# A change to a kernel

A Trainium2 kernel in Tile for eight cores. Each change is traced through the code before it is run; then its result is given, and at the end why.

## The inputs

From the reference program:

~~~python
kernel_name = 'mk_seq_preln_d2_jaxref_r8_c6674a'
~~~

The reference program's inputs, by name, type and shape, before any split over the cores:

~~~text
L0_attn_x: bfloat16 [32, 256, 128]
L0_attn_Wkqv: bfloat16 [16, 128, 264]
L0_attn_bkqv: bfloat16 [16, 264]
L0_attn_Wp: bfloat16 [128, 128]
L0_attn_bp: bfloat16 [128]
L0_ffn_gate_w: bfloat16 [16, 128]
L0_ffn_e_bias: bfloat16 [16]
L0_ffn_gate_proj: bfloat16 [16, 64, 128]
L0_ffn_up_proj: bfloat16 [16, 64, 128]
L0_ffn_down_proj: bfloat16 [16, 128, 64]
L0_ffn_shared_gate_w: bfloat16 [64, 128]
L0_ffn_shared_up_w: bfloat16 [64, 128]
L0_ffn_shared_down_w: bfloat16 [128, 64]
L1_attn_wq: bfloat16 [128, 128]
L1_attn_wk: bfloat16 [128, 128]
L1_attn_wv: bfloat16 [128, 128]
L1_attn_wo: bfloat16 [128, 128]
L1_ffn_w1: bfloat16 [128, 512]
L1_ffn_b1: bfloat16 [512]
L1_ffn_w2: bfloat16 [512, 128]
L1_ffn_b2: bfloat16 [128]
~~~

## The kernel

This version passes the check below. Parts that the changes do not touch are left out, as marked.

~~~python
import math
from concourse import mybir
import concourse.bass as bass
dt = mybir.dt
A = mybir.AluOpType
AF = mybir.ActivationFunctionType
AX = mybir.AxisListType
BF = dt.bfloat16
F32 = dt.float32
NB = 4
NT = 2
H = 16
def input_shard_spec():
    return {"L0_attn_x": (("core_a", "core_b", "hbm"), None, None)}
def kernel(tc, ins, outs):
    nc = tc.nc
    V, S, G, T = nc.vector, nc.scalar, nc.gpsimd, nc.tensor
    out = outs[0]
    from contextlib import ExitStack
    with ExitStack() as es:
        es.enter_context(nc.allow_low_precision(reason="bf16 operands"))
        wp = es.enter_context(tc.sbuf_pool(name="w", bufs=1))
        sb = es.enter_context(tc.sbuf_pool(name="sb", bufs=2))
        ps = es.enter_context(tc.psum_pool(name="ps", bufs=1))
        def big(name="big"):
            return ps.tile([128, 1024], F32, name=name, tag="big", bufs=2)
        def qs(name="qs", dtype=F32):
            return ps.tile([128, 512 if dtype == F32 else 1024], dtype, name=name, tag="qs", bufs=2)
        def sm(name="sm", dtype=F32):
            return ps.tile([128, 512 if dtype == F32 else 1024], dtype, name=name, tag="sm", bufs=1)
        def acc(name="acc"):
            return ps.tile([128, 512], F32, name=name, tag="acc", bufs=1)
        nc.scalar.preload_act_table_set("exp_and_others")
        x0 = wp.tile([128, NB, NT, 128], BF, name="x0")
        xin = ins["L0_attn_x"].rearrange("b (p t) d -> p b t d", t=NT)
        wkqv = sb.tile([128, H, 264], BF, name="wkqv", tag="hp", bufs=2)
# ... lines 37 to 39 left out
        bq = wp.tile([16, 264], BF, name="bq")
# ... lines 41 to 45 left out
        bvr = wp.tile([1, 144], BF, name="bvr")
# ... lines 47 to 49 left out
        wpj = wp.tile([128, 128], BF, name="wpj")
        nc.sync.dma_start(out=wpj[:], in_=ins["L0_attn_Wp"][:, :])
        bpr = wp.tile([1, 128], BF, name="bpr")
        nc.sync.dma_start(out=bpr[:], in_=ins["L0_attn_bp"][:].unsqueeze(0))
        gwn = wp.tile([16, 128], BF, name="gwn")
        nc.sync.dma_start(out=gwn[:], in_=ins["L0_ffn_gate_w"][:, :])
        b1r = wp.tile([1, 512], BF, name="b1r")
        nc.sync.dma_start(out=b1r[:], in_=ins["L1_ffn_b1"][:].unsqueeze(0))
        ebr = wp.tile([128, 16], BF, name="ebr")
        nc.sync.dma_start(out=ebr[:], in_=ins["L0_ffn_e_bias"][:].unsqueeze(0).to_broadcast([128, 16]))
        gpn = sb.tile([128, 8, 128], BF, name="gpn", tag="zc", bufs=5)
        nc.sync.dma_start(out=gpn[:], in_=ins["L0_ffn_gate_proj"].rearrange("(a e) i h -> (e i) a h", e=2))
        upn = sb.tile([128, 8, 128], BF, name="upn", tag="zc", bufs=5)
        nc.sync.dma_start(out=upn[:], in_=ins["L0_ffn_up_proj"].rearrange("(a e) i h -> (e i) a h", e=2))
        dpn = sb.tile([128, 16, 64], BF, name="dpn", tag="zc", bufs=5)
        nc.sync.dma_start(out=dpn[:], in_=ins["L0_ffn_down_proj"].rearrange("e h i -> h e i"))
        sgu = wp.tile([128, 128], BF, name="sgu")
        nc.sync.dma_start(out=sgu[0:64], in_=ins["L0_ffn_shared_gate_w"][:, :])
        nc.sync.dma_start(out=sgu[64:128], in_=ins["L0_ffn_shared_up_w"][:, :])
        sdn = wp.tile([128, 64], BF, name="sdn")
        nc.sync.dma_start(out=sdn[:], in_=ins["L0_ffn_shared_down_w"][:, :])
        wl1 = wp.tile([128, 4, 128], BF, name="wl1")
        for i, n in enumerate(("wq", "wk", "wv", "wo")):
            nc.sync.dma_start(out=wl1[:, i], in_=ins["L1_attn_" + n][:, :])
        w1 = wp.tile([128, 512], BF, name="w1")
        nc.sync.dma_start(out=w1[:], in_=ins["L1_ffn_w1"][:, :])
        w2 = wp.tile([128, 4, 128], BF, name="w2")
        nc.sync.dma_start(out=w2[:], in_=ins["L1_ffn_w2"].rearrange("(c p) d -> p c d", p=128))
        b2r = wp.tile([1, 128], BF, name="b2r")
        nc.sync.dma_start(out=b2r[:], in_=ins["L1_ffn_b2"][:].unsqueeze(0))
        ident = wp.tile([128, 128], BF, name="ident")
# ... lines 81 to 83 left out
        ones = wp.tile([1, 256], BF, name="ones")
        G.memset(ones[:], 1.0)
        mhalf = wp.tile([128, 2], F32, name="mhalf")
        G.memset(mhalf[:], -0.5)
        epsb = wp.tile([128, 1], F32, name="epsb")
        V.memset(epsb[:], 1e-5)
        warm = wp.tile([128, 512], BF, name="warm")
# ... lines 91 to 96 left out
        def act_last(i):
            lastact[0] = i
        def after(f, kind):
            if kind not in fence:
                fence[kind] = lastact[0]
            if fence[kind] is None:
                return f()
            with tc.issue_after(fence[kind].ins):
                return f()
        def ln_stats(xt, b0, nb):
            st = sb.tile([128, nb, NT, 6], F32, name="st", bufs=4)
            mv = sb.tile([128, nb, NT, 2], F32, name="mv", bufs=4)
            for b in range(nb):
                for t in range(NT):
                    V.bn_stats(st[:, b, t], xt[:, b0 + b, t])
            for b in range(nb):
                for t in range(NT):
                    V.bn_aggr(mv[:, b, t], st[:, b, t])
            return mv
        def rstd_act(rs, var):
            after(lambda: S.activation(rs, var, AF.Sqrt, bias=epsb[:]), "sqrt")
            V.reciprocal(rs, rs)
        def rstd_pool(mv):
            rs = sb.tile([128, NT], F32, name="rs", bufs=4)
            V.tensor_scalar(rs[:], mv[:, 0, :, 1], 1e-5, None, A.add)
            G.tensor_tensor(rs[:], rs[:], mhalf[:], A.pow)
            return rs
        def ln_apply(xt, b, mv, rs, xT, neng, ceng, pt, natural=False):
            xh = sb.tile([128, NT, 128], BF, name="xh", bufs=3)
            if neng in ("act", "mix"):
                nb_ = sb.tile([128, NT], F32, name="nb_", bufs=3)
                V.scalar_tensor_tensor(nb_[:], mv[:, :, 0], -1.0, rs, A.mult, A.mult)
            for t in range(NT):
                if neng == "act" or (neng == "mix" and t):
                    S.activation(xh[:, t], xt[:, b, t], AF.Identity, bias=nb_[:, t:t + 1], scale=rs[:, t:t + 1])
                else:
                    (V if neng == "mix" else neng).tensor_scalar(xh[:, t], xt[:, b, t], mv[:, t, 0:1], rs[:, t:t + 1], A.subtract, A.mult)
            for t in range(NT):
                T.transpose(pt[:, 128 * t:128 * t + 128], xh[:, t], ident[:])
            dst, src = xT[:, 256 * b:256 * b + 256], pt[:, 0:256]
            if natural:
                dst, src = dst.rearrange("p (i t) -> p t i", t=NT), src.rearrange("p (t i) -> p t i", t=NT)
            (S.copy if ceng == "act" else V.tensor_copy)(dst, src)
        def layernorm_T(xt, b, xT, neng=None, ceng="dve"):
            mv = ln_stats(xt, b, 1)
            if ceng == "act":
                rs = sb.tile([128, NT], F32, name="rs", bufs=4)
                rstd_act(rs[:], mv[:, 0, :, 1])
            else:
                rs = rstd_pool(mv)
            ln_apply(xt, b, mv[:, 0], rs[:], xT, neng or V, ceng, sm("pt", BF))
        x1T = wp.tile([128, 1024], BF, name="x1T")
        for b0 in (0, 2):
            mv = ln_stats(x0, b0, 2)
            rs = sb.tile([128, 2, NT], F32, name="rs0")
            V.tensor_scalar(rs[:], mv[:, :, :, 1], 1e-5, None, A.add)
            powi = G.tensor_tensor(rs[:], rs[:], mhalf[:].unsqueeze(2).to_broadcast([128, 2, NT]), A.pow)
            for b in (b0, b0 + 1):
                ln_apply(x0, b, mv[:, b - b0], rs[:, b - b0], x1T, V, "act", qs("pt0", BF), natural=True)
        mh = wp.tile([128, H, 128], BF, name="mh")
        qb = wp.tile([128, H], F32, name="qb")
        bqT = wp.tile([128, H], BF, name="bqT")
# ... lines 159 to 161 left out
        def prep_m(g):
            pw = big("pw")
            pwb = pw[:].bitcast(BF)
            for j in range(4):
# ... lines 166 to 168 left out
            wT = sb.tile([128, 4, 2, 128], BF, name="wT", tag="sq", bufs=2)
            wTg = wT[:].rearrange("p a s d -> p (a s d)")
            V.tensor_copy(wTg, pwb[:, 0:1024])
            pm = big("pm")
            for j in range(4):
                h = 4 * g + j
# ... lines 175 to 180 left out
        wv0 = wp.tile([128, 144], BF, name="wv0")
        def prep_v():
            V.tensor_copy(wv0[:, 0:128].rearrange("p (h e) -> p h e", e=8), wkqv[:, :, 256:264])
            V.tensor_copy(wv0[:, 128:144], qb[:])
        ebl = wp.tile([128, NB, NT, H], F32, name="ebl")
        rsum = wp.tile([128, NB * NT], F32, name="rsum")
        va = wp.tile([128, NB, NT, H, 9], BF, name="va")
        lrec = wp.tile([128, NB, NT, H], F32, name="lrec")
        x1 = wp.tile([128, NB, NT, 128], F32, name="x1")
        x2T = wp.tile([128, 1024], BF, name="x2T")
        scale = 1.0 / math.sqrt(128.0)
        def l0_v(b, safe=False):
            pv = qs("pv")
            p3 = pv[:, 0:288].rearrange("p (t c) -> p t c", t=NT)
            for t in range(NT):
                tok = slice(256 * b + 128 * t, 256 * b + 128 * t + 128)
                T.matmul(p3[:, t], lhsT=x1T[:, tok], rhs=wv0[:], start=True, stop=False)
                T.matmul(p3[:, t], lhsT=ones[:, 0:128], rhs=bvr[:], start=False, stop=True)
            pvv = p3[:, :, 0:128].rearrange("p t (h e) -> p t h e", e=8)
            if safe:
                V.tensor_copy(va[:, b, :, :, 0:8], pvv)
                G.memset(va[:, b, :, :, 8:9], 1.0)
            else:
                S.activation(ebl[:, b], p3[:, :, 128:144], AF.Exp, scale=scale)
                V.tensor_tensor(va[:, b, :, :, 0:8], pvv, ebl[:, b].unsqueeze(3).to_broadcast([128, NT, H, 8]), A.mult)
                G.tensor_copy(va[:, b, :, :, 8:9], ebl[:, b].unsqueeze(3))
        qTs = {}
        def l0_q(b, g, safe=False):
            if g == 0:
                qTs[b] = sb.tile([128, H, 256], BF, name="qT", tag="qT", bufs=2)
            qT = qTs[b]
            for k in range(2):
                h0 = 4 * g + 2 * k
                pq = qs("pq")
                for j in range(2):
                    T.matmul(pq[:, 256 * j:256 * j + 256], lhsT=mh[:, h0 + j], rhs=x1T[:, 256 * b:256 * b + 256])
                if safe:
                    V.tensor_tensor(qT[:, h0:h0 + 2], pq[:].rearrange("p (j n) -> p j n", j=2),
                                    qb[:, h0:h0 + 2].unsqueeze(2).to_broadcast([128, 2, 256]), A.add)
                else:
                    (S.copy if g % 2 == 1 and k == 1 else V.tensor_copy)(qT[:, h0:h0 + 2].rearrange("p j n -> p (j n)"), pq[:])
        def l0_attention(b, hook=None):
            qT = qTs[b]
            p0 = sb.tile([128, H, 256], BF, name="p0", tag="hp", bufs=2)
            p1 = sb.tile([128, H, 128], BF, name="p1", tag="zc", bufs=5)
            po = acc("po")
            exp = lambda f: f()
            def av(hs):
                for h in hs:
                    T.matmul(po[:, 9 * h:9 * h + 9], lhsT=p0[:, h, 0:128], rhs=va[:, b, 0, h], start=(h == 0), stop=False)
                    o = 144 + 9 * h
                    T.matmul(po[:, o:o + 9], lhsT=p0[:, h, 128:256], rhs=va[:, b, 0, h], start=False, stop=False)
                    T.matmul(po[:, o:o + 9], lhsT=p1[:, h], rhs=va[:, b, 1, h], start=False, stop=(h == H - 1))
            for g in range(4):
                pS = big("pS")
                for k in range(2):
                    h0 = 4 * g + 2 * k
                    T.matmul(pS[:, 512 * k:512 * k + 512], lhsT=x1T[:, 256 * b:256 * b + 128], rhs=qT[:, h0:h0 + 2, :])
                act_last(exp(lambda: S.activation(p0[:, 4 * g:4 * g + 4].rearrange("p a n -> p (a n)"), pS[:], AF.Exp, scale=scale)))
                G.affine_select(p0[:, 4 * g:4 * g + 4, 0:128], p0[:, 4 * g:4 * g + 4, 0:128],
                                pattern=[[0, 4], [1, 128]], compare_op=A.is_ge, fill=0.0, base=0, channel_multiplier=-1)
                if g % 2 == 1:
                    h0 = 4 * (g - 1)
                    pS = big("pS1")
                    for k in range(2):
                        T.matmul(pS[:, 512 * k:512 * k + 512], lhsT=x1T[:, 256 * b + 128:256 * b + 256],
                                 rhs=qT[:, h0 + 4 * k:h0 + 4 * k + 4, 128:256])
                    act_last(exp(lambda: S.activation(p1[:, h0:h0 + 8].rearrange("p a n -> p (a n)"), pS[:], AF.Exp, scale=scale)))
                    G.affine_select(p1[:, h0:h0 + 8], p1[:, h0:h0 + 8],
                                    pattern=[[0, 8], [1, 128]], compare_op=A.is_ge, fill=0.0, base=0, channel_multiplier=-1)
                if hook is not None:
                    hook(g)
                if b + 1 < NB:
                    if g == 2:
                        l0_v(b + 1)
                    l0_q(b + 1, g)
                if g == 2:
                    av(range(0, 8))
            av(range(8, 16))
            l0_finish(b, po)
        def l0_finish(b, po):
            po4 = po[:, 0:288].rearrange("p (a e) -> p a e", e=9)
            lr = lrec[:, b].rearrange("p t h -> p (t h)")
            V.reciprocal(lr, po4[:, :, 8])
            sa = sb.tile([128, NT, 128], BF, name="sa")
            V.tensor_tensor(sa[:].rearrange("p t (h e) -> p (t h) e", e=8), po4[:, :, 0:8],
                            lr.unsqueeze(2).to_broadcast([128, 32, 8]), A.mult)
            proj_residual(sa, b, wpj, bpr, x0, x1, natural=True)
            layernorm_T(x1, b, x2T, V)
        def proj_residual(sa, b, w, brow, xi, xo, natural=False):
            pt = sm("ptp", BF)
            for t in range(NT):
                T.transpose(pt[:, 128 * t:128 * t + 128], sa[:, t], ident[:])
            saT = sb.tile([128, 256], BF, name="saT")
            V.tensor_copy(saT[:], pt[:, 0:256])
            pp = sm("pp")
            for t in range(NT):
                o = pp[:, 128 * t:128 * t + 128]
                T.matmul(o, lhsT=saT[:, t:256:2] if natural else saT[:, 128 * t:128 * t + 128], rhs=w, start=True, stop=brow is None)
                if brow is not None:
                    T.matmul(o, lhsT=ones[:, 0:128], rhs=brow[:], start=False, stop=True)
            V.tensor_tensor(xo[:, b].rearrange("p t d -> p (t d)"), xi[:, b].rearrange("p t d -> p (t d)"), pp[:, 0:256], A.add)
        tri4 = wp.tile([128, 4, 4], dt.uint32, name="tri4")
        V.memset(tri4[:], 0)
        for g in range(1, 4):
            V.memset(tri4[:, g, 0:g], 1)
        eb5 = wp.tile([128, 16], F32, name="eb5")
        V.tensor_scalar(eb5[:], ebr[:], 0.5, None, A.add)
        zfill = wp.tile([128, 16], F32, name="zfill")
        for e in range(16):
            V.memset(zfill[:, e:e + 1], -1e-30 * (e + 1))
        selp = wp.tile([128, 8, 2, 64], BF, name="selp")
# ... lines 293 to 296 left out
        bdm = wp.tile([128, 4, 9], F32, name="bdm")
# ... lines 298 to 300 left out
        wTt = wp.tile([128, 1024], BF, name="wTt")
        with tc.issue_after(powi.ins):
            G.memset(wTt[:], 0.0)
        gwT = wp.tile([128, 16], BF, name="gwT")
        def router(c, safe=False):
            NT = 4
# ... lines 307 to 309 left out
            sc = sb.tile([128, NT, 16], F32, name="sc")
            f = lambda a: a[:].rearrange("p t e -> p (t e)")
            ch = sb.tile([128, NT, 16], F32, name="ch")
            if safe:
                S.activation(f(sc), pl[:, 0:64], AF.Exp, scale=-1.0)
                V.tensor_scalar(f(sc), f(sc), 1.0, None, A.add)
                V.reciprocal(f(sc), f(sc))
                V.tensor_tensor(ch[:], sc[:], ebr[:].unsqueeze(1).to_broadcast([128, NT, 16]), A.add)
            else:
                S.activation(f(sc), pl[:, 0:64], AF.Tanh, scale=0.5)
                V.scalar_tensor_tensor(ch[:], sc[:], 0.5, eb5[:].unsqueeze(1).to_broadcast([128, NT, 16]), A.mult, A.add)
            c4 = ch[:].rearrange("p t (g j k) -> p (t g) j k", j=2, k=2)
            hi = sb.tile([128, 16, 2], F32, name="hi")
            pr2 = sb.tile([128, 16, 2], F32, name="lo")
            V.tensor_tensor(hi[:], c4[:, :, :, 0], c4[:, :, :, 1], A.max)
            V.tensor_tensor(pr2[:], c4[:, :, :, 0], c4[:, :, :, 1], A.add)
            t1 = sb.tile([128, 2, 16], F32, name="t1")
            V.tensor_tensor(t1[:, 0], hi[:, :, 0], hi[:, :, 1], A.add)
            V.tensor_tensor(t1[:, 1], pr2[:, :, 0], pr2[:, :, 1], A.max)
            gs = sb.tile([128, NT, 4], F32, name="gs")
            V.tensor_tensor(gs[:].rearrange("p t g -> p (t g)"), t1[:, 0], t1[:, 1], A.max)
            if not safe:
                V.tensor_scalar(f(sc), f(sc), 0.5, 0.5, A.mult, A.add)
            cm = sb.tile([128, NT, 4, 4], F32, name="cm")
            ce = sb.tile([128, NT, 4, 4], F32, name="ce")
# ... lines 335 to 341 left out
            rk = sb.tile([128, NT, 4], F32, name="rk")
            V.tensor_reduce(rk[:].rearrange("p t g -> p (t g)"), cm[:].rearrange("p t g k -> p (t g) k"), AX.X, A.add)
            tp = sb.tile([128, NT, 16], F32, name="tp")
            V.tensor_copy(tp[:], zfill[:].unsqueeze(1).to_broadcast([128, NT, 16]))
            gmf = sb.tile([128, NT, 16], dt.uint32, name="gmf")
            V.tensor_scalar(gmf[:].rearrange("p t (g k) -> p (t g) k", k=4),
                            rk[:].rearrange("p t g -> p (t g)").unsqueeze(2).to_broadcast([128, 16, 4]), 2.0, None, A.is_lt)
            V.copy_predicated(f(tp), f(gmf), f(ch))
            m8 = sb.tile([128, NT, 8], F32, name="m8")
# ... lines 351 to 353 left out
            q8 = sb.tile([128, NT, 16], F32, name="q8")
            for t in range(NT):
                V.match_replace(out=q8[:, t], in_to_replace=m8[:, t], in_values=tp[:, t], imm_value=1e30)
            wr = sb.tile([128, NT, 16], F32, name="wr")
            V.scalar_tensor_tensor(f(wr), f(q8), 1e29, f(sc), A.is_ge, A.mult)
            V.tensor_reduce(rsum[:, 4 * c:4 * c + 4], wr[:], AX.X, A.add)
            sm_ = sb.tile([128, NT], F32, name="sm_")
            V.tensor_scalar(sm_[:], rsum[:, 4 * c:4 * c + 4], 1e-20, 1.0 / 2.5, A.add, A.mult)
            V.reciprocal(sm_[:], sm_[:])
            wb = sb.tile([128, NT, 16], BF, name="wb")
# ... lines 364 to 369 left out
        guT = wp.tile([128, 2, 8, 128], BF, name="guT")
        sguT = wp.tile([128, 128], BF, name="sguT")
        dT = wp.tile([128, 8, 128], BF, name="dT")
        sdT = wp.tile([64, 128], BF, name="sdT")
        wl1T = wp.tile([128, 4, 128], BF, name="wl1T")
        def prep_router():
            pt = sm("ptg", BF)
            T.transpose(pt[:, 0:16], gwn[:], ident[0:16, 0:16])
            V.tensor_copy(gwT[:], pt[:, 0:16])
        def prep_moe():
            for s, src in ((0, gpn), (1, upn)):
                pt = qs("ptm", BF)
                for a in range(8):
                    T.transpose(pt[:, 128 * a:128 * a + 128], src[:, a], ident[:])
                V.tensor_copy(guT[:, s].rearrange("p a d -> p (a d)"), pt[:])
            pt = qs("ptm", BF)
            for a in range(8):
                T.transpose(pt[:, 128 * a:128 * a + 128], dpn[:, 2 * a:2 * a + 2].rearrange("p e i -> p (e i)"), ident[:])
            V.tensor_copy(dT[:].rearrange("p a d -> p (a d)"), pt[:])
            pt = qs("ptm", BF)
            T.transpose(pt[:, 0:128], sgu[:], ident[:])
            T.transpose(pt[0:64, 128:256], sdn[:], ident[:])
            for i in range(4):
                T.transpose(pt[:, 256 + 128 * i:384 + 128 * i], wl1[:, i], ident[:])
            V.tensor_copy(sguT[:], pt[:, 0:128])
            V.tensor_copy(sdT[:], pt[0:64, 128:256])
            V.tensor_copy(wl1T[:].rearrange("p a d -> p (a d)"), pt[:, 256:768])
        x2 = wp.tile([128, NB, NT, 128], F32, name="x2")
        x3T = wp.tile([128, 1024], BF, name="x3T")
        hTs = {}
        def moe_up(c):
            tok = slice(512 * c, 512 * c + 512)
            hT = hTs[c] = sb.tile([128, 9, 512], BF, name="hT", tag="hp", bufs=2)
            for a in (8, 0, 1, 2, 3, 4, 5, 6, 7):
                pg = big("pg")
                n = 128 if a < 8 else 64
                if a < 8:
                    T.matmul(pg[:, 0:512], lhsT=guT[:, 0, a], rhs=x2T[:, tok])
                    T.matmul(pg[:, 512:1024], lhsT=guT[:, 1, a], rhs=x2T[:, tok])
                else:
                    T.matmul(pg[0:64, 0:512], lhsT=sguT[:, 0:64], rhs=x2T[:, tok])
                    T.matmul(pg[0:64, 512:1024], lhsT=sguT[:, 64:128], rhs=x2T[:, tok])
                sg = sb.tile([128, 512], BF, name="sg", bufs=4)
                act_last(after(lambda: S.activation(sg[0:n], pg[0:n, 0:512], AF.Silu), f"silu{c}"))
                V.tensor_tensor(hT[0:n, a], sg[0:n], pg[0:n, 512:1024], A.mult)
                yield
        def moe_down(c, offload):
            hT = hTs[c]
            tok = slice(512 * c, 512 * c + 512)
            for a in range(8):
                pw = qs("pwb")
                T.matmul(pw[:], lhsT=selp[:, a].rearrange("p j i -> p (j i)"), rhs=wTt[:, tok])
                if offload:
                    wb = sb.tile([128, 512], BF, name="wbs", tag="h1", bufs=4)
                    S.copy(wb[:], pw[:])
                    (G if a % 2 == 0 and a < 6 else V).tensor_tensor(hT[:, a], hT[:, a], wb[:], A.mult)
                else:
                    V.tensor_tensor(hT[:, a], hT[:, a], pw[:], A.mult)
                yield
            py = sm("py")
            for t in range(4):
                o = py[:, 128 * t:128 * t + 128]
                tt = slice(128 * t, 128 * t + 128)
                T.matmul(o, lhsT=hT[0:64, 8, tt], rhs=sdT[:], start=True, stop=False)
                for a in range(8):
                    T.matmul(o, lhsT=hT[:, a, tt], rhs=dT[:, a], start=False, stop=(a == 7))
                if t == 1:
                    yield
            b = 2 * c
            V.tensor_tensor(x2[:, b:b + 2].rearrange("p b t d -> p (b t d)"), x1[:, b:b + 2].rearrange("p b t d -> p (b t d)"), py[:], A.add)
            yield
            mv = ln_stats(x2, b, 2)
            rs = sb.tile([128, 2, NT], F32, name="rs2")
            if c == 0:
                V.tensor_scalar(rs[:], mv[:, :, :, 1], 1e-5, None, A.add)
                G.tensor_tensor(rs[:], rs[:], mhalf[:].unsqueeze(2).to_broadcast([128, 2, NT]), A.pow)
            else:
                rstd_act(rs[:], mv[:, :, :, 1])
            yield
            pt = sm("pt3", BF)
            for bb in range(2):
                xh = sb.tile([128, NT, 128], BF, name="xh", bufs=3)
                nb_ = sb.tile([128, NT], F32, name="nb_", bufs=3)
                V.scalar_tensor_tensor(nb_[:], mv[:, bb, :, 0], -1.0, rs[:, bb], A.mult, A.mult)
                for t in range(NT):
                    if t == 0:
                        V.tensor_scalar(xh[:, t], x2[:, b + bb, t], mv[:, bb, t, 0:1], rs[:, bb, t:t + 1], A.subtract, A.mult)
                    else:
                        S.activation(xh[:, t], x2[:, b + bb, t], AF.Identity, bias=nb_[:, t:t + 1], scale=rs[:, bb, t:t + 1])
                for t in range(NT):
                    o = 256 * bb + 128 * t
                    T.transpose(pt[:, o:o + 128], xh[:, t], ident[:])
            V.tensor_copy(x3T[:, tok], pt[:, 0:512])
            yield
        call = wp.tile([128, NB, NT, 32], F32, name="call")
        fq = [wp.tile([128, NT, 16, 32], BF, name=f"fq{i}") for i in range(2)]
        fk = [wp.tile([128, NT, 16, 32], BF, name=f"fk{i}") for i in range(2)]
# ... lines 467 to 475 left out
        v9 = wp.tile([128, NB, NT, H, 9], BF, name="v9")
        nv9 = wp.tile([128, NB, NT, H, 9], BF, name="nv9")
        with tc.issue_after(powi.ins):
            G.memset(v9[:, :, :, :, 8:9], 1.0)
        with tc.issue_after(powi.ins):
            G.memset(nv9[:, :, :, :, 8:9], -1.0)
        lrec1 = wp.tile([128, NB, NT, H], F32, name="lrec1")
        fqT = wp.tile([128, NB, 4, 256], BF, name="fqT")
        fkT = wp.tile([128, NB, 4, 256], BF, name="fkT")
        gbd = wp.tile([128, NB, 4, 36], BF, name="gbd")
        x3 = wp.tile([128, NB, NT, 128], F32, name="x3")
        x4T = wp.tile([128, 1024], BF, name="x4T")
        def l1_features_gen(b):
            Fq, Fk = fq[b % 2], fk[b % 2]
            pqkv = big("pqkv")
            p3 = pqkv[:].rearrange("p (t c) -> p t c", t=NT)
            for t in range(NT):
                T.matmul(p3[:, t, 0:384], lhsT=x3T[:, 256 * b + 128 * t:256 * b + 128 * t + 128],
                         rhs=wl1T[:, 0:3].rearrange("p a d -> p (a d)"))
            qkv = sb.tile([128, NT, 384], F32, name="qkv", bufs=2)
            S.copy(qkv[:], p3[:, :, 0:384])
            vv = qkv[:, :, 256:384].rearrange("p t (h e) -> p t h e", e=8)
            G.tensor_copy(v9[:, b, :, :, 0:8], vv)
            G.tensor_scalar(nv9[:, b, :, :, 0:8], vv, -1.0, 0.0, A.mult, A.add)
            sq = sb.tile([128, NT, 32, 8], F32, name="sq", tag="sq", bufs=2)
            G.tensor_tensor(sq[:].rearrange("p t h e -> p t (h e)"), qkv[:, :, 0:256], qkv[:, :, 0:256], A.mult)
            yield
            n2 = sb.tile([128, NT, 32], F32, name="n2")
            V.tensor_reduce(n2[:].rearrange("p t h -> p (t h)"), sq[:].rearrange("p t h e -> p (t h) e"), AX.X, A.add)
            c = call[:, b]
            V.tensor_scalar(c, n2[:], -1.0, 1.0, A.mult, A.add)
            al = sb.tile([128, NT, 32], F32, name="al")
            V.reciprocal(al[:], c)
            yield
            qh = sb.tile([128, NT, 32, 8], BF, name="qh")
            V.tensor_tensor(qh[:], qkv[:, :, 0:256].rearrange("p t (h e) -> p t h e", e=8),
                            al[:].unsqueeze(3).to_broadcast([128, NT, 32, 8]), A.mult)
            G.tensor_copy(Fq[:, :, :, 0:8], qh[:, :, 0:16])
            G.tensor_scalar(Fk[:, :, :, 0:8], qh[:, :, 16:32], -4.0, 0.0, A.mult, A.add)
            sq2 = sb.tile([128, NT, 32, 8], F32, name="sq2", tag="sq", bufs=2)
            S.activation(sq2[:].rearrange("p t h e -> p (t h e)"), qh[:].rearrange("p t h e -> p (t h e)"), AF.Square)
            V.tensor_reduce(n2[:].rearrange("p t h -> p (t h)"), sq2[:].rearrange("p t h e -> p (t h) e"), AX.X, A.add)
            yield
            aa = sb.tile([128, NT, 32, 2], F32, name="aa")
            V.tensor_tensor(aa[:, :, 0:16, 0], n2[:, :, 0:16], c[:, :, 0:16], A.mult)
            V.tensor_copy(aa[:, :, 0:16, 1], al[:, :, 0:16])
            V.scalar_tensor_tensor(aa[:, :, 16:32, 1], n2[:, :, 16:32], 2.0, c[:, :, 16:32], A.mult, A.mult)
            V.tensor_scalar(aa[:, :, 16:32, 0], al[:, :, 16:32], 2.0, None, A.mult)
            hb = sb.tile([128, NT, 32, 2], BF, name="hb")
            lb = sb.tile([128, NT, 32, 2], BF, name="lb")
# ... lines 526 to 531 left out
            G.tensor_copy(Fk[:, :, :, 10:14:3], lb[:, :, 16:32])
            for F, FT in ((Fq, fqT), (Fk, fkT)):
                yield
                pt = qs("ptf", BF)
                for g in range(4):
                    for t in range(NT):
                        T.transpose(pt[:, 256 * g + 128 * t:256 * g + 128 * t + 128],
                                    F[:, t, 4 * g:4 * g + 4].rearrange("p h r -> p (h r)"), ident[:])
                (V.tensor_copy if F is Fq else S.copy)(FT[:, b].rearrange("p g n -> p (g n)"), pt[:])
            yield
            pg = qs("pgb")
            for g in range(4):
                for t in range(NT):
                    T.matmul(pg[:, 36 * g:36 * g + 36], lhsT=Fk[:, t, 4 * g:4 * g + 4].rearrange("p h r -> p (h r)"),
                             rhs=v9[:, b, t, 4 * g:4 * g + 4].rearrange("p h e -> p (h e)"), start=(t == 0), stop=(t == 1))
            V.tensor_tensor(gbd[:, b], pg[:, 0:144].rearrange("p (g c) -> p g c", g=4),
                            bdm[:].rearrange("p j e -> p (j e)").unsqueeze(1).to_broadcast([128, 4, 36]), A.mult)
        unit = [0]
        def l1_attention(b, filler):
            po = acc("po1")
            for g in range(4):
                for t in range(NT):
                    T.matmul(po[:, 144 * t + 36 * g:144 * t + 36 * g + 36], lhsT=fqT[:, b, g, 128 * t:128 * t + 128],
                             rhs=gbd[:, b, g], start=(g == 0 and t == 0), stop=False)
            def av(hp, tT):
                for k in range(2):
                    h = 2 * hp + k
                    for t in range(NT):
                        for m in range(NT):
                            T.matmul(po[:, 144 * t + 9 * h:144 * t + 9 * h + 9], lhsT=tT[:, k, m, 128 * t:128 * t + 128],
                                     rhs=nv9[:, b, m, h], start=False, stop=(h == H - 1 and t == 1 and m == 1))
            pend = []
            for hp in range(8):
                pz = big("pz")
                for k in range(2):
                    h = 2 * hp + k
                    g, j = h // 4, h % 4
                    for m in range(NT):
                        T.matmul(pz[:, 512 * k + 256 * m:512 * k + 256 * m + 256],
                                 lhsT=fkT[32 * j:32 * j + 32, b, g, 128 * m:128 * m + 128],
                                 rhs=fqT[32 * j:32 * j + 32, b, g, :])
                tT = sb.tile([128, 2, NT, 256], BF, name="tT", bufs=5)
                tt = tT[:].rearrange("p h m n -> p (h m n)")
                u = unit[0]
                unit[0] += 1
                kind = (2, 0, 2, 0, 2, 0, 2, 1)[u % 8]
                if kind == 0:
                    z2 = sb.tile([128, 1024], F32, name="z2", tag="zc", bufs=5)
                    S.activation(z2[:], pz[:], AF.Square)
                    after(lambda: S.activation(tt, z2[:], AF.Sqrt, bias=neg1[:]), "sqrt")
                elif kind == 1:
                    u_ = sb.tile([128, 1024], BF, name="u_", bufs=2)
                    V.tensor_scalar(u_[:], pz[:], -1.0, 0.0, A.add, A.max)
                    y_ = sb.tile([128, 1024], BF, name="y_", bufs=1)
                    V.tensor_scalar(y_[:], u_[:], 2.0, None, A.add)
                    z2 = sb.tile([128, 1024], BF, name="z2", tag="zc", bufs=5)
                    V.tensor_tensor(z2[:], y_[:], u_[:], A.mult)
                    after(lambda: S.activation(tt, z2[:], AF.Sqrt, bias=tiny[:]), "sqrt")
                else:
                    z2 = sb.tile([128, 1024], F32, name="zc", tag="zc", bufs=5)
                    V.tensor_scalar(z2[:], pz[:], 1.0, None, A.max)
                    G.tensor_tensor(z2[:], z2[:], z2[:], A.mult)
                    after(lambda: S.activation(tt, z2[:], AF.Sqrt, bias=neg1[:]), "sqrt")
                pend.append((hp, tT))
                if len(pend) > 3:
                    av(*pend.pop(0))
                filler()
            for p in pend:
                av(*p)
            return l1_norm(b, po)
        def l1_norm(b, po):
            po4 = po[:, 0:288].rearrange("p (a e) -> p a e", e=9)
            lr = lrec1[:, b].rearrange("p t h -> p (t h)")
            V.reciprocal(lr, po4[:, :, 8])
            sa = sb.tile([128, NT, 128], BF, name="sa")
            V.tensor_tensor(sa[:].rearrange("p t (h e) -> p (t h) e", e=8), po4[:, :, 0:8],
                            lr.unsqueeze(2).to_broadcast([128, 32, 8]), A.mult)
            return sa
        def l1_post_gen(b, sa, dst):
            proj_residual(sa, b, wl1T[:, 3], None, x2, x3)
            yield
            layernorm_T(x3, b, x4T, "mix", "act")
            yield
            yield from ffn_gen(b, dst)
        neg1 = wp.tile([128, 1], F32, name="neg1")
        V.memset(neg1[:], -1.0 + 1e-6)
        tiny = wp.tile([128, 1], F32, name="tiny")
        V.memset(tiny[:], 1e-6)
        YW = NT * 128 + 1
        yo = wp.tile([128, NB, YW], BF, name="yo")
        with tc.issue_after(powi.ins):
            G.memset(yo[:, :, YW - 1:YW], 0.0)
        every = wp.tile([128, NB, 8, YW], BF, name="every")
        def ffn_gen(b, dst):
            tb = slice(256 * b, 256 * b + 256)
            rT = sb.tile([128, 4, 256], BF, name="rT")
            ph2 = [qs("ph"), qs("ph")]
            for c in range(4):
                o = ph2[c // 2][:, 256 * (c % 2):256 * (c % 2) + 256]
                T.matmul(o, lhsT=w1[:, 128 * c:128 * c + 128], rhs=x4T[:, tb], start=True, stop=False)
                T.matmul(o, lhsT=b1r[:, 128 * c:128 * c + 128], rhs=ones[:], start=False, stop=True)
            for c in range(2):
                r2 = rT[:, 2 * c:2 * c + 2].rearrange("p a n -> p (a n)")
                if c:
                    S.activation(r2, ph2[c][:], AF.Relu)
                else:
                    V.tensor_scalar(r2, ph2[c][:], 0.0, None, A.max)
            yield
            py = qs("py2")
            for t in range(NT):
                o = py[:, 128 * t:128 * t + 128]
                for c in range(4):
                    T.matmul(o, lhsT=rT[:, c, 128 * t:128 * t + 128], rhs=w2[:, c], start=(c == 0), stop=False)
                T.matmul(o, lhsT=ones[:, 0:128], rhs=b2r[:], start=False, stop=True)
            V.tensor_tensor(dst[:, b, 0:256], x3[:, b].rearrange("p t d -> p (t d)"), py[:, 0:256], A.add)
        onesq = wp.tile([128, 128], BF, name="onesq")
        with tc.issue_after(powi.ins):
            G.memset(onesq[:], 1.0)
        bad = wp.tile([128, 1], dt.int32, name="bad")
        def guard():
            okm = sb.tile([128, 1032], BF, name="okm", tag="sq", bufs=2)
            o = 0
            for src, n, tests in ((lrec[:].rearrange("p b t h -> p (b t h)"), 128, ((1e-20, A.is_ge), (1e20, A.is_le))),
                                  (ebl[:].rearrange("p b t h -> p (b t h)"), 128, ((1e-8, A.is_ge), (1e8, A.is_le))),
                                  (call[:].rearrange("p b t h -> p (b t h)"), 256, ((-1.0, A.is_le), (-1e6, A.is_ge))),
                                  (rsum[:], 8, ((1e-3, A.is_ge),))):
                for v, op in tests:
                    V.tensor_scalar(okm[:, o:o + n], src, v, 1.0, op, A.mult)
                    o += n
            pk = qs("pk")
            for i in range(3):
                T.matmul(pk[:, 0:344], lhsT=onesq[:], rhs=okm[:, 344 * i:344 * i + 344], start=(i == 0), stop=(i == 2))
            cnt = sb.tile([128, 1], F32, name="cnt")
            V.tensor_reduce(cnt[:], pk[:, 0:344], AX.X, A.add)
            V.tensor_scalar(yo[:, 2, YW - 1:YW], cnt[:], 128.0 * 1032.0 - 0.5, None, A.is_lt)
        def l0_safe(b):
            l0_v(b, True)
            for g in range(4):
                l0_q(b, g, True)
            qT = qTs[b]
            po = acc("po")
            for t in range(NT):
                for h in range(H):
                    pS = qs("pSs")
                    T.matmul(pS[:, 0:256], lhsT=qT[:, h, 128 * t:128 * t + 128], rhs=x1T[:, 256 * b:256 * b + 256])
                    s_ = sb.tile([128, 256], F32, name="s_", tag="sq", bufs=2)
# ... lines 678 to 680 left out
                    nm = sb.tile([128, 1], F32, name="nm")
                    V.tensor_reduce(nm[:], s_[:], AX.X, A.max)
                    V.tensor_scalar(nm[:], nm[:], -scale, None, A.mult)
                    pr = sb.tile([128, 256], BF, name="pr", tag="saT")
                    S.activation(pr[:], s_[:], AF.Exp, scale=scale, bias=nm[:])
                    av_rows(po, t, h, pr, va[:, b])
            l0_finish(b, po)
        def av_rows(po, t, h, pr, v):
            pt = sm("pts", BF)
            for m in range(NT):
                T.transpose(pt[:, 128 * m:128 * m + 128], pr[:, 128 * m:128 * m + 128], ident[:])
            pT = sb.tile([128, 256], BF, name="pT", tag="sa")
            V.tensor_copy(pT[:], pt[:, 0:256])
            o = 144 * t + 9 * h
            for m in range(NT):
                T.matmul(po[:, o:o + 9], lhsT=pT[:, 128 * m:128 * m + 128], rhs=v[:, m, h],
                         start=(t == 0 and h == 0 and m == 0), stop=(t == 1 and h == H - 1 and m == 1))
        def l1_safe(b, identf, selc):
# ... lines 699 to 704 left out
            n2 = sb.tile([128, NT, 32], F32, name="n2")
            c = sb.tile([128, NT, 32], F32, name="al")
            FT = []
            for k in range(2):
                F = sb.tile([128, NT, 16, 32], F32, name="Fs", tag="zc", bufs=5)
                V.memset(F[:].rearrange("p t h r -> p (t h r)"), 0.0)
                qk = p3[:, :, 128 * k:128 * k + 128].rearrange("p t (h e) -> p t h e", e=8)
                sq = sb.tile([128, NT, 16, 8], F32, name="sqs", tag="sq", bufs=2)
# ... lines 713 to 715 left out
                for t in range(NT):
                    V.tensor_reduce(n2[:, t, 16 * k:16 * k + 16], sq[:, t], AX.X, A.add)
                V.tensor_scalar(c[:, :, 16 * k:16 * k + 16], n_, -1.0, 1.0, A.mult, A.add)
                V.memset(F[:, :, :, 8 + (1 - k):9 + (1 - k)], 1.0)
                V.tensor_copy(F[:, :, :, 8 + k:9 + k], n_.unsqueeze(3))
                if k == 1:
                    V.tensor_scalar(F[:, :, :, 0:8], F[:, :, :, 0:8], -2.0, None, A.mult)
                    V.tensor_copy(F[:, :, :, 10:11], c[:, :, 16:32].unsqueeze(3))
                fT = sb.tile([128, 4, 256], F32, name="fTs", tag="zc", bufs=5)
                for g in range(4):
# ... lines 726 to 728 left out
                    S.copy(fT[:, g], pt[:, 0:256])
                FT.append(fT)
            fqs, fks = FT
            po = acc("po1")
            for t in range(NT):
                for h in range(H):
                    g, j = h // 4, h % 4
                    r = slice(32 * j, 32 * j + 32)
                    pz = qs("pzs")
                    T.matmul(pz[:, 0:256], lhsT=fqs[r, g, 128 * t:128 * t + 128], rhs=fks[r, g])
                    T.matmul(pz[:, 256:512], lhsT=selc[r], rhs=fks[r, g])
                    ds = sb.tile([128, 256], F32, name="ds", tag="sg", bufs=4)
                    V.tensor_scalar(ds[:], pz[:, 256:512], c[:, t, h:h + 1], 1e-6, A.mult, A.max)
                    V.reciprocal(ds[:], ds[:])
                    rs = sb.tile([128, 256], F32, name="rss", tag="h1", bufs=4)
                    V.tensor_tensor(ds[:], ds[:], pz[:, 0:256], A.mult)
                    V.tensor_scalar(ds[:], ds[:], 0.0, None, A.max)
                    S.activation(rs[:], ds[:], AF.Sqrt)
                    V.tensor_scalar(ds[:], ds[:], 1.0, None, A.add)
                    S.activation(ds[:], ds[:], AF.Sqrt)
                    V.tensor_tensor(rs[:], rs[:], ds[:], A.add)
                    nm = sb.tile([128, 1], F32, name="nm")
                    V.tensor_reduce(nm[:], rs[:], AX.X, A.min)
                    V.reciprocal(rs[:], rs[:])
                    V.tensor_scalar(rs[:], rs[:], nm[:], None, A.mult)
                    pr = sb.tile([128, 256], BF, name="pr", tag="saT")
                    V.tensor_tensor(pr[:], rs[:], rs[:], A.mult)
                    av_rows(po, t, h, pr, v9[:, b])
            return l1_norm(b, po)
        def fallback():
            identf = sb.tile([128, 128], F32, name="identf", tag="qh")
            V.tensor_copy(identf[:], ident[:])
            selc = sb.tile([128, 128], F32, name="selc", tag="qh")
            G.memset(selc[:], 0.0)
            for j in range(4):
                G.affine_select(selc[:], selc[:], pattern=[[0, 128]], compare_op=A.not_equal, fill=1.0,
                                base=-(32 * j + 10), channel_multiplier=1)
            for b in range(NB):
                l0_safe(b)
            for c in range(2):
                drain([router(c, True)])
                drain([moe_up(c)])
                drain([moe_down(c, False)])
            for b in range(NB):
                sa = l1_safe(b, identf[:], selc)
                drain([l1_post_gen(b, sa, yo)])
        fgen = {b: l1_features_gen(b) for b in range(NB)}
        def step(gens, n=1):
            def run():
                k = n
                while gens and k:
                    try:
                        next(gens[0])
                        k -= 1
                    except StopIteration:
                        gens.pop(0)
            return run
        def drain(gens):
            for g in gens:
                for _ in g:
                    pass
        def hook0(g):
            if g < 2:
                prep_m(g + 2)
                l0_q(0, g + 2)
            if g == 1:
                prep_v()
                l0_v(0)
                prep_router()
# ... lines 798 to 800 left out
        r = [router(0), router(1)]
        def weave(main, gens):
            fill = step(gens)
            for _ in main:
                fill()
            drain(gens)
        def hook3(g):
            if g == 2:
                drain([r[0]])
        for b in range(NB):
            l0_attention(b, {0: hook0, 3: hook3}.get(b))
            if b == 0:
                prep_moe()
            if b == 1:
                next(r[0])
        drain([moe_up(0)])
        next(r[1])
        drain([moe_down(0, True)])
        weave(moe_up(1), [fgen[0]])
        od = out.rearrange("(r b) (p t) d -> p b r (t d)", b=NB, t=NT)
        def send(cc, b):
            cc.remote_dma_broadcast_einops(every[:, b], yo[:, b], remote_sem=cc.sems[b], repeat="R p f -> S p R f")
        def receive(cc, b):
            cc.wait_inc(cc.sems[b], 16, acquire=[every[:, b]])
            nc.sync.dma_start(out=od[:, b], in_=every[:, b, :, 0:256])
        with tc.collective(replica_groups=[list(range(8))], shared_outs=[every[:]], sems=NB) as cc:
            post = []
            for b in range(NB):
                gens = post + [[r[1], moe_down(1, False), fgen[1]], [fgen[2]], [fgen[3]], []][b]
                sa = l1_attention(b, step(gens, 3 if b == 0 else 2))
                drain(gens)
                post = [l1_post_gen(b, sa, yo)]
                if b == 2:
                    guard()
                if b > 0:
                    send(cc, b - 1)
            drain(post)
            send(cc, NB - 1)
            for b in range(3):
                receive(cc, b)
            V.tensor_reduce(bad[:], every[:, 2, :, YW - 1], AX.X, A.max)
            flag = nc.values_load(bad[0:1, 0:1], min_val=0, max_val=1)
            receive(cc, 3)
        with tc.If(flag > 0):
            fence.update(silu0=None, silu1=None, sqrt=None, exp3=None)
            fallback()
            with tc.collective(replica_groups=[list(range(8))], shared_outs=[every[:]], sems=NB) as cc:
                for b in range(NB):
                    send(cc, b)
                for b in range(NB):
                    receive(cc, b)
~~~

## The check

Each version is built for the chip and then run in the instruction-level simulator with its race detector on. The run must end, and the outputs must be finite and agree with the reference within bounds. A version can fail by a data race, a semaphore race, a deadlock, NaN or inf, wrong values, a read of memory that it has not written, or a refusal by the build. The simulator fills memory that was never written with NaN and refuses most reads of bytes that still belong to an earlier tile. Tile gives a tile its slot at its first write; tiles of one tag take their slots in the order in which the code first writes them, while other ready work may be reordered; a deadlock over slots is found when the kernel is built.

## Change 1, to the kernel above

~~~diff
--- before.py
+++ after.py
@@ -219,6 +219,7 @@
                                     qb[:, h0:h0 + 2].unsqueeze(2).to_broadcast([128, 2, 256]), A.add)
                 else:
                     (S.copy if g % 2 == 1 and k == 1 else V.tensor_copy)(qT[:, h0:h0 + 2].rearrange("p j n -> p (j n)"), pq[:])
+        tails = []
         def l0_attention(b, hook=None):
             qT = qTs[b]
             p0 = sb.tile([128, H, 256], BF, name="p0", tag="hp", bufs=2)
@@ -250,14 +251,20 @@
                                     pattern=[[0, 8], [1, 128]], compare_op=A.is_ge, fill=0.0, base=0, channel_multiplier=-1)
                 if hook is not None:
                     hook(g)
+                if g == 1:
+                    for f in tails:
+                        f()
+                    tails.clear()
                 if b + 1 < NB:
                     if g == 2:
                         l0_v(b + 1)
                     l0_q(b + 1, g)
                 if g == 2:
                     av(range(0, 8))
-            av(range(8, 16))
-            l0_finish(b, po)
+            def tail():
+                av(range(8, 16))
+                l0_finish(b, po)
+            tails.append(tail)
         def l0_finish(b, po):
             po4 = po[:, 0:288].rearrange("p (a e) -> p a e", e=9)
             lr = lrec[:, b].rearrange("p t h -> p (t h)")
@@ -547,58 +554,53 @@
             V.tensor_tensor(gbd[:, b], pg[:, 0:144].rearrange("p (g c) -> p g c", g=4),
                             bdm[:].rearrange("p j e -> p (j e)").unsqueeze(1).to_broadcast([128, 4, 36]), A.mult)
         unit = [0]
-        def l1_attention(b, filler):
-            po = acc("po1")
-            for g in range(4):
+        def l1_unit(b, hp):
+            pz = big("pz")
+            for k in range(2):
+                h = 2 * hp + k
+                g, j = h // 4, h % 4
+                for m in range(NT):
+                    T.matmul(pz[:, 512 * k + 256 * m:512 * k + 256 * m + 256],
+                             lhsT=fkT[32 * j:32 * j + 32, b, g, 128 * m:128 * m + 128],
+                             rhs=fqT[32 * j:32 * j + 32, b, g, :])
+            tT = sb.tile([128, 2, NT, 256], BF, name="tT", bufs=5)
+            tt = tT[:].rearrange("p h m n -> p (h m n)")
+            u = unit[0]
+            unit[0] += 1
+            kind = (2, 0, 2, 0, 2, 0, 2, 1)[u % 8]
+            if kind == 0:
+                z2 = sb.tile([128, 1024], F32, name="z2", tag="zc", bufs=5)
+                S.activation(z2[:], pz[:], AF.Square)
+                after(lambda: S.activation(tt, z2[:], AF.Sqrt, bias=neg1[:]), "sqrt")
+            elif kind == 1:
+                u_ = sb.tile([128, 1024], BF, name="u_", bufs=2)
+                V.tensor_scalar(u_[:], pz[:], -1.0, 0.0, A.add, A.max)
+                y_ = sb.tile([128, 1024], BF, name="y_", bufs=1)
+                V.tensor_scalar(y_[:], u_[:], 2.0, None, A.add)
+                z2 = sb.tile([128, 1024], BF, name="z2", tag="zc", bufs=5)
+                V.tensor_tensor(z2[:], y_[:], u_[:], A.mult)
+                after(lambda: S.activation(tt, z2[:], AF.Sqrt, bias=tiny[:]), "sqrt")
+            else:
+                z2 = sb.tile([128, 1024], F32, name="zc", tag="zc", bufs=5)
+                V.tensor_scalar(z2[:], pz[:], 1.0, None, A.max)
+                G.tensor_tensor(z2[:], z2[:], z2[:], A.mult)
+                after(lambda: S.activation(tt, z2[:], AF.Sqrt, bias=neg1[:]), "sqrt")
+            return tT
+        po1 = {}
+        def l1_av(b, hp, tT):
+            if hp == 0:
+                po1[b] = acc("po1")
+                for g in range(4):
+                    for t in range(NT):
+                        T.matmul(po1[b][:, 144 * t + 36 * g:144 * t + 36 * g + 36], lhsT=fqT[:, b, g, 128 * t:128 * t + 128],
+                                 rhs=gbd[:, b, g], start=(g == 0 and t == 0), stop=False)
+            for k in range(2):
+                h = 2 * hp + k
                 for t in range(NT):
-                    T.matmul(po[:, 144 * t + 36 * g:144 * t + 36 * g + 36], lhsT=fqT[:, b, g, 128 * t:128 * t + 128],
-                             rhs=gbd[:, b, g], start=(g == 0 and t == 0), stop=False)
-            def av(hp, tT):
-                for k in range(2):
-                    h = 2 * hp + k
-                    for t in range(NT):
-                        for m in range(NT):
-                            T.matmul(po[:, 144 * t + 9 * h:144 * t + 9 * h + 9], lhsT=tT[:, k, m, 128 * t:128 * t + 128],
-                                     rhs=nv9[:, b, m, h], start=False, stop=(h == H - 1 and t == 1 and m == 1))
-            pend = []
-            for hp in range(8):
-                pz = big("pz")
-                for k in range(2):
-                    h = 2 * hp + k
-                    g, j = h // 4, h % 4
                     for m in range(NT):
-                        T.matmul(pz[:, 512 * k + 256 * m:512 * k + 256 * m + 256],
-                                 lhsT=fkT[32 * j:32 * j + 32, b, g, 128 * m:128 * m + 128],
-                                 rhs=fqT[32 * j:32 * j + 32, b, g, :])
-                tT = sb.tile([128, 2, NT, 256], BF, name="tT", bufs=5)
-                tt = tT[:].rearrange("p h m n -> p (h m n)")
-                u = unit[0]
-                unit[0] += 1
-                kind = (2, 0, 2, 0, 2, 0, 2, 1)[u % 8]
-                if kind == 0:
-                    z2 = sb.tile([128, 1024], F32, name="z2", tag="zc", bufs=5)
-                    S.activation(z2[:], pz[:], AF.Square)
-                    after(lambda: S.activation(tt, z2[:], AF.Sqrt, bias=neg1[:]), "sqrt")
-                elif kind == 1:
-                    u_ = sb.tile([128, 1024], BF, name="u_", bufs=2)
-                    V.tensor_scalar(u_[:], pz[:], -1.0, 0.0, A.add, A.max)
-                    y_ = sb.tile([128, 1024], BF, name="y_", bufs=1)
-                    V.tensor_scalar(y_[:], u_[:], 2.0, None, A.add)
-                    z2 = sb.tile([128, 1024], BF, name="z2", tag="zc", bufs=5)
-                    V.tensor_tensor(z2[:], y_[:], u_[:], A.mult)
-                    after(lambda: S.activation(tt, z2[:], AF.Sqrt, bias=tiny[:]), "sqrt")
-                else:
-                    z2 = sb.tile([128, 1024], F32, name="zc", tag="zc", bufs=5)
-                    V.tensor_scalar(z2[:], pz[:], 1.0, None, A.max)
-                    G.tensor_tensor(z2[:], z2[:], z2[:], A.mult)
-                    after(lambda: S.activation(tt, z2[:], AF.Sqrt, bias=neg1[:]), "sqrt")
-                pend.append((hp, tT))
-                if len(pend) > 3:
-                    av(*pend.pop(0))
-                filler()
-            for p in pend:
-                av(*p)
-            return l1_norm(b, po)
+                        T.matmul(po1[b][:, 144 * t + 9 * h:144 * t + 9 * h + 9], lhsT=tT[:, k, m, 128 * t:128 * t + 128],
+                                 rhs=nv9[:, b, m, h], start=False, stop=(h == H - 1 and t == 1 and m == 1))
+            return l1_norm(b, po1[b]) if hp == 7 else None
         def l1_norm(b, po):
             po4 = po[:, 0:288].rearrange("p (a e) -> p a e", e=9)
             lr = lrec1[:, b].rearrange("p t h -> p (t h)")
@@ -813,6 +815,9 @@
                 prep_moe()
             if b == 1:
                 next(r[0])
+        for f in tails:
+            f()
+        tails.clear()
         drain([moe_up(0)])
         next(r[1])
         drain([moe_down(0, True)])
@@ -824,18 +829,31 @@
             cc.wait_inc(cc.sems[b], 16, acquire=[every[:, b]])
             nc.sync.dma_start(out=od[:, b], in_=every[:, b, :, 0:256])
         with tc.collective(replica_groups=[list(range(8))], shared_outs=[every[:]], sems=NB) as cc:
-            post = []
-            for b in range(NB):
-                gens = post + [[r[1], moe_down(1, False), fgen[1]], [fgen[2]], [fgen[3]], []][b]
-                sa = l1_attention(b, step(gens, 3 if b == 0 else 2))
-                drain(gens)
-                post = [l1_post_gen(b, sa, yo)]
+            def finish(b, sa):
+                yield from l1_post_gen(b, sa, yo)
                 if b == 2:
                     guard()
-                if b > 0:
-                    send(cc, b - 1)
-            drain(post)
-            send(cc, NB - 1)
+                send(cc, b)
+            queue = [r[1], moe_down(1, False), fgen[1], fgen[2], fgen[3]]
+            pend = []
+            def retire():
+                b, hp, tT = pend.pop(0)
+                sa = l1_av(b, hp, tT)
+                if sa is not None:
+                    queue.insert(0, finish(b, sa))
+            for b in range(NB):
+                if fgen[b] in queue:
+                    k = queue.index(fgen[b])
+                    drain(queue[:k + 1])
+                    del queue[:k + 1]
+                for hp in range(8):
+                    pend.append((b, hp, l1_unit(b, hp)))
+                    if len(pend) > 3:
+                        retire()
+                    step(queue, 3 if b == 0 else 2)()
+            while pend:
+                retire()
+            drain(queue)
             for b in range(3):
                 receive(cc, b)
             V.tensor_reduce(bad[:], every[:, 2, :, YW - 1], AX.X, A.max)
~~~

### Trace

1. The hunks in order.
 - `tails = []` before `l0_attention`: a Python list, no memory.
 - In `l0_attention`: at `g == 1` the stored tails run; `av(range(8, 16))` and `l0_finish(b, po)` move into `tail()`, appended at the end. This touches `po` (tag `acc`, 1 buf), `p0` (tag `hp`, 2), `p1` (tag `zc`, 5), tag `sm` (1), `lrec`, `x1`, `x2T`.
 - `l1_attention` is split into `l1_unit` (tag `big`, `zc`, `tT` with 5 bufs) and `l1_av` (tag `acc`).
 - After the layer-0 loop, the remaining tail runs before `moe_up(0)`.
 - In the collective, `finish`, `queue`, `pend` and `retire` replace the per-batch loop; this touches `yo`, `every` and `cc.sems[b]`.

2. Deferred `po` and slots. Does `po` of batch b+1 claim the only `acc` slot before batch b has let go? First write of `po(1)` is `av(range(0, 8))` at `g == 2` of `l0_attention(1)`; `tail(0)` ran at `g == 1`, ending with the `V.reciprocal` and `V.tensor_tensor` reads of `po(0)`. The release precedes the new first write, so `acc` has no cycle. For `hp`: `wkqv` and `p0(0)` fill two slots, `p0(1)` takes the slot of `wkqv`, whose last printed reader is `prep_v` in `hook0`. `p0(2)` needs `p0(0)`, last read in `tail(0)`, already emitted. `hT(0)` needs `p0(2)`, read by `tail(2)` inside batch 3. These close.

3. Tag `zc`, five slots: `gpn`, `upn`, `dpn`, `p1(0)`, `p1(1)`. `p1(2)` needs `gpn`, read by `prep_moe` after batch 0; `p1(3)` needs `upn`, read there too. No cycle shows. `p1(0)` and `p1(1)` survive until their tails, which is well inside the five.

4. The accumulation across the gap. `po` gets `start=(h == 0)` in heads 0 to 7 and further `start=False` matmuls in the tail. Does anything else start a group in that bank meanwhile? Tag `acc` is its own bank, and two live tiles do not share one; hooks, `l0_v`, `l0_q` and `prep_moe` use `qs`, `big`, `sm`. The Trainium skill's PSUM page says `first_mm` clears bits only in the bank holding the output, so the partial sums in `po` stand.

5. Who now writes `x2T`, and who reads it? The writer is `layernorm_T(x1, b, x2T, V)` inside `l0_finish(b, po)`, covering `xT[:, 256 * b:256 * b + 256]`. By batch:
 - batch 0: tails empty at `g == 1`; `tail(0)` appended at the end.
 - batch 1: `tail(0)` runs at `g == 1`, writing columns 0 to 255; `tail(1)` appended at the end.
 - batch 2: `tail(1)` runs at `g == 1`, writing columns 256 to 511.
 - batch 3: `tail(2)`, columns 512 to 767; `tail(3)` runs after the loop.
 The reader to set against this is `if b == 1: next(r[0])`, which stays directly after `l0_attention(1)`. At that point only columns 0 to 255 have been emitted.

6. Does the first `next(r[0])` need columns 256 to 511? `router(0)` sets `NT = 4`, then three lines are left out. Directly after them, `S.activation(f(sc), pl[:, 0:64], AF.Tanh, scale=0.5)` reads 64 logit columns: 4 tiles of 128 tokens by 16 experts, 512 tokens, that is batches 0 and 1. `rsum[:, 4 * c:4 * c + 4]` confirms four token tiles per c. The matmuls filling `pl` are among the unseen lines, and their source cannot be quoted. `x2T` is the transposed normed activation which the expert matmuls take as `x2T[:, tok]` with `tok` 512 wide. No yield is printed between the function head and the Tanh. A yield hidden in the three lines is the one way the read could be postponed; allocating `pl`, the loop and the matmul already account for three.

7. Could Tile order the late write before the early read? Dependencies are recorded instruction by instruction as the code emits them. The matmul of tiles 2 and 3 is emitted with no earlier writer of columns 256 to 511, so no read-after-write edge exists for it. The copy in `tail(1)` is emitted later and becomes a write after that read. It is therefore held behind the matmul. `x2T` already has its slot from batch 0, in the pool `wp` with one buffer, and no other printed line writes those columns. The matmul takes bytes that were never written: NaN fill. In the old code `l0_finish(1, po)` ran before `l0_attention(1)` returned, which is exactly what covered this read.

8. Does the consequence reach the output? Router tiles 2 and 3 carry NaN through `sc`, `ch` and the weights to `wTt` and the MoE of batch 1. Nothing recomputes `router(0)` on the main path; the later `drain([r[0]])` in `hook3` only continues from the first yield. `router(1)` is safe: `next(r[1])` follows `drain([moe_up(0)])`, after all tails.

9. Layer-1 pipeline. `pend` holds at most four `tT`, below the five slots. After batch 0 it holds units 5, 6, 7; batch 1 retires them at hp 0, 1, 2. On retiring `(0, 7)`, `l1_norm` reads `po1[0]` before `l1_av(1, 0)` writes the next `acc` tile at hp 3. No deadlock there.

10. Queue order. By b = 1, the calls of `step(queue, 3)` in batch 0 have ended `r[1]`, `moe_down(1, False)` and `fgen[1]`, so `py` held over a yield in tag `sm` cannot meet `finish(0)`, inserted at hp 2. A half-run `fgen[3]` may be pre-empted, but its printed PSUM tiles are read before each yield. `guard()` runs in `finish(2)`, inserted in batch 3 after `fgen[3]` had ended, so all of `call` is written. Each `send(cc, b)` uses its own `cc.sems[b]`, follows the `yo` writes, and the flag column of batch 2 is set before it goes.

11. Weighing. Slots, PSUM groups and the collective close. The one fault is the router for batches 0 and 1 reading `x2T[:, 256:512]` ahead of its only writer, certain on every schedule because program order fixes it, subject only to the three unseen router lines. The forecast is failure by a read of never-written memory; NaN downstream would be its symptom.

Verdict before the run: it reads memory that it has not written, or goes out of bounds (chance of passing: 4 in 100).

### Result

The version read memory that it had not written, or went out of bounds.

~~~text
concourse.bass_interp.WorkerFailure: Worker process crashed during simulation: 1 (exit code 1), 2 (exit code 1), 3 (exit code 1), 4 (exit code 1), 5 (exit code 1), 6 (exit code 1), 7 (exit code 1), 8 (exit code 1)
Worker 1 raised RuntimeError: Attempt to read data for sbuf tensor x2T_237 (id: 49) accessed memory that's uninitialized
(The other workers' errors are in this exception's `raised`, and on stderr.)
~~~

## Trying a fix

Steps 5 and 7 found it: the message's `x2T_237` is `x2T`, whose columns 256 to 511 come only from `tail(1)`, traced after `next(r[0])`. That call must follow batch 2's `g == 1` and precede `hook3`; `b == 2` supplies this and keeps the deferred tails.

~~~diff
--- before.py
+++ after.py
@@ -814,5 +814,5 @@
             if b == 0:
                 prep_moe()
-            if b == 1:
+            if b == 2:
                 next(r[0])
         for f in tails:
~~~

`l0_attention(2)` runs `tail(1)` before it returns, so all 512 columns for `router(0)` have a writer first. `hook3` still finishes the router at `g == 2` of batch 3, before `moe_down(0, True)` reads `wTt`. As before, one layer-0 finish falls between the router's first yield and its drain. The remaining risks are the unseen router lines and a fault in the layer-1 queue, which the first run never reached; slot counts there appear to close. Chance of passing: 88 in 100.

The patched version passed the check.

The run confirms that `router(0)` can start once batch 2 has issued `tail(1)`, and that the layer-1 queue hid no second fault in this check; the patched version was not run on a chip. The patch cures the fault. "come only from `tail(1)`" holds for the main path: `l0_safe(1)` writes them too. The router's start moves one batch later; batch 2 after its `g == 1` block would also do.

## Why change 1 failed

Tile's dependencies follow the access history in the order in which the code issues instructions: a read with no earlier writer gets no edge, and the later copy is merely held behind it. In the passing kernel `l0_finish(1, po)` ran before `l0_attention(1)` returned, which protected the router's first step. On a chip (not run) the failing version's order would feed leftover SBUF bytes to the routing of batch 1, so harm.

The trace in hindsight. The forecast was right, and steps 5 to 7 decided it. Recounted: 4 tiles times 128 is 512 tokens; `pend` peaks at four against five `tT` slots; `finish(0)` enters the queue at hp 2 of batch 1. Step 6 rested on the left-out router lines and guessed what they hold; the message settles that the source is this buffer and that no early yield postponed the read. Step 8's path of NaN to the output was not run, since the simulator stopped at the read. That step also leaves out `guard()`, which tests `rsum` and can send the kernel to `fallback()`, where `router(c, True)` is run again; so whether NaN would have reached the output stays open. The slot, PSUM and collective closings of steps 2 to 4, 9 and 10 gain support from the pass of the patched version, which keeps those lines.

To carry over. When a change defers the tail of a loop body by an iteration, list each buffer the tail writes and check every consumer that followed the tail's old place, between iterations or inside the next one: it must still be issued after the writers of all the columns it reads.
